# A change to a kernel

A Trainium2 kernel in Tile for eight cores. Each change is traced through the code before it is run; then its result is given, and at the end why.

## The inputs

From the reference program:

~~~python
kernel_name = 'mk_conv_preact_d2_conv_nhwc768_28efdd'
~~~

The reference program's inputs, by name, type and shape, before any split over the cores:

~~~text
x: bfloat16 [4, 32, 32, 768]
L0_conv_Wqkv: bfloat16 [768, 2304]
L0_conv_Wproj: bfloat16 [768, 768]
L0_conv_bproj: bfloat16 [768]
L0_conv_rel_pos_h: bfloat16 [63, 64]
L0_conv_rel_pos_w: bfloat16 [63, 64]
L1_conv_qkv_w: bfloat16 [768, 2304]
L1_conv_qkv_b: bfloat16 [2304]
L1_conv_proj_w: bfloat16 [768, 768]
L1_conv_proj_b: bfloat16 [768]
L1_conv_rel_pos_h: bfloat16 [95, 64]
L1_conv_rel_pos_w: bfloat16 [95, 64]
~~~

## The kernel

This version passes the check below. Lines that stand in the diff are not repeated here, as marked.

~~~python
import concourse.bass as bass
import concourse.tile as tile
from concourse import mybir
BF = mybir.dt.bfloat16
HF = mybir.dt.float16
F32 = mybir.dt.float32
AF = mybir.ActivationFunctionType
OP = mybir.AluOpType
AX = mybir.AxisListType
GROUPS = [list(range(8))]
NSYNC = mybir.DependencyInfo(mybir.DependencyClass.NoSync, mybir.DependencyReason.DATA)
XW = 768 + 4
def input_shard_spec():
    return {}
def kernel(tc, ins, outs):
    nc = tc.nc
    x = ins["x"].rearrange("b h w c -> b (h w) c")
    out = outs[0].rearrange("b h w c -> b (h w) c")
    V, S, G, T, SP = nc.vector, nc.scalar, nc.gpsimd, nc.tensor, nc.sync
    pid = SP.partition_id()
    hsel = pid // 4
    gsel = pid % 4
    from contextlib import ExitStack
    es = ExitStack()
# ... lines 25 to 31 stand in the diff
        pp = P("pp", 6)
        sm = P("sm", 4)
        ps_s = es.enter_context(tc.psum_pool(name="ps_s", bufs=2))
        ps_o = es.enter_context(tc.psum_pool(name="ps_o", bufs=2))
        ps_m = es.enter_context(tc.psum_pool(name="ps_m", bufs=2))
        ident = cst.tile([128, 128], BF, name="ident")
        G.memset(ident[:], 0.0)
        G.affine_select(out=ident[:], in_=ident[:], compare_op=OP.not_equal, fill=1.0,
                        base=0, pattern=[[-1, 128]], channel_multiplier=1)
        identh = cst.tile([128, 128], HF, name="identh")
        V.tensor_copy(identh[:], ident[:])
        anti = cst.tile([128, 32], BF, name="anti")
        G.memset(anti[:], 0.0)
        for b in range(4):
            sl = anti[32 * b:32 * b + 32, :]
            G.affine_select(out=sl, in_=sl, compare_op=OP.not_equal, fill=1.0,
                            base=-31, pattern=[[1, 32]], channel_multiplier=1)
        gm = cst.tile([128, 128], F32, name="gm")
        G.memset(gm[:], 0.25)
        gmv = gm[:].rearrange("p (g r) -> p g r", r=4)
        G.affine_select(out=gmv, in_=gmv, compare_op=OP.is_ge, fill=0.0, base=0,
                        pattern=[[-4, 32], [0, 4]], channel_multiplier=1)
        G.affine_select(out=gmv, in_=gmv, compare_op=OP.is_ge, fill=0.0, base=3,
                        pattern=[[4, 32], [0, 4]], channel_multiplier=-1)
        mhalf = cst.tile([128, 1], F32, name="mhalf")
        G.memset(mhalf[:], -0.5)
        kx = [[cst.tile([128, 1024], HF, name=f"kx{b}{j}") for j in range(3)] for b in range(2)]
# ... lines 59 to 92 stand in the diff
                kh = kx[b][j][base:base + 32, :].rearrange("p (h w) -> p h w", h=32)
                kw = kx[b][j][base + 32:base + 64, :].rearrange("p (h w) -> p h w", h=32)
# ... lines 95 to 132 stand in the diff
                for c in range(6):
                    T.matmul(pt[:, 0:384], bvr[:, c, :], wp1[:, c, n * 384:n * 384 + 384],
                             start=(c == 0), stop=False)
                T.matmul(pt[:, 0:384], ones[:], pbr[:, n * 384:n * 384 + 384], start=False, stop=True)
                V.tensor_copy(bout[:, n * 384:n * 384 + 384], pt[:, 0:384])
        def gn_coeffs(me):
            pt = ps_m.tile([128, 2], F32, name="m")
            T.matmul(pt[:], gm[:], me, start=True, stop=True)
# ... lines 141 to 176 stand in the diff
            res["xn"] = xn
            yield 0
        def prep1(xr, res):
# ... lines 180 to 190 stand in the diff
        def qkv(slot, wq, bias, rel, res, both=False):
# ... lines 192 to 278 stand in the diff
                sp = ps_s.tile([128, 2, 512], F32, name="s")
                for u in range(2):
                    kt = 2 * kp + u
# ... lines 282 to 296 stand in the diff
            for n, (hf, head, kp) in enumerate(units):
                if kp == 0:
                    po = ps_o.tile([128, 4, 65], F32, name="o")
                pr = pp.tile([128, 2, 512], BF, name="pr")
                S.activation(pr[:], sps.pop(n)[:], AF.Exp)
                if n + 2 < 24:
                    scores(n + 2)
                filler(n)
                for u in range(2):
                    kt = 2 * kp + u
                    for qs in range(4):
                        m = T.matmul(po[:, qs, :], pr[:, u, qs * 128:qs * 128 + 128],
                                     vx[slot][:, kt, head, :],
                                     start=(kt == 0 and qs == 0), stop=(kt == 7), skip_group_check=True)
                        if kt == 0:
                            if qs == 0:
                                first = m
                            else:
                                tc.add_manual_dep(m.ins, first.ins.name, NSYNC, reason="bank clear first")
                if kp == 3:
                    rc = sm.tile([128, 4, 1], F32, name="rc")
# ... lines 318 to 332 stand in the diff
                pt = ps_m.tile([128, 6, 128], HF, name="m")
# ... lines 334 to 345 stand in the diff
                for c in range(6):
                    T.matmul(pt[:], wpv[:, c, :, j], oT[:, c, :, :], start=(c == 0), stop=(c == 5),
                             skip_group_check=True)
                    if c == 0:
                        for i in range(2):
# ... lines 351 to 357 stand in the diff
                src = x1own[step][:, i, :, :].rearrange("p j q -> p (j q)")
                V.tensor_copy(xs[:, 4 * i:4 * i + 4, 0:768], src.unsqueeze(1).to_broadcast([128, 4, 768]))
                st = sm.tile([128, 2, 6], F32, name="bnst1")
                for hh in range(2):
# ... lines 362 to 422 stand in the diff
~~~

## The check

Each version is built for the chip and then run in the instruction-level simulator with its race detector on. The run must end, and the outputs must be finite and agree with the reference within bounds. A version can fail by a data race, a semaphore race, a deadlock, NaN or inf, wrong values, a read of memory that it has not written, or a refusal by the build. The simulator fills memory that was never written with NaN and refuses most reads of bytes that still belong to an earlier tile. Tile gives a tile its slot at its first write; tiles of one tag take their slots in the order in which the code first writes them, while other ready work may be reordered; a deadlock over slots is found when the kernel is built.

## Change 1, to the kernel above

~~~diff
--- before.py
+++ after.py
@@ -25,7 +25,7 @@
     with es:
         P = lambda name, bufs=1: es.enter_context(tc.sbuf_pool(name=name, bufs=bufs))
         cst = P("cst")
-        xin = P("xin", 8)
+        xin = P("xin", 4)
         xtp = P("xtp", 2)
         big = P("big", 2)
         one = P("one", 1)
@@ -59,34 +59,39 @@
         vx = [cst.tile([128, 8, 3, 65], HF, name=f"vx{b}") for b in range(2)]
         def load_x(step):
             ts = []
-            for t in range(8):
-                tl = xin.tile([128, 768], BF, name="xtok")
-                SP.dma_start(out=tl[:], in_=x[bass.ds(hsel * 2 + step, 1), t * 128:(t + 1) * 128, :]
-                             .rearrange("b p c -> (b p) c"))
+            for t in range(4):
+                tl = xin.tile([128, 2, 768], BF, name="xtok")
+                SP.dma_start(out=tl[:], in_=x[bass.ds(hsel * 2 + step, 1), t * 256:(t + 1) * 256, :]
+                             .rearrange("b (a p) c -> (b p) a c", p=128))
                 ts.append(tl)
             return ts
-        def load_w(layer, w, b):
+        def load_w(layer, w):
             wq = cst.tile([128, 6, 576], BF, name=f"wq{layer}", tag="wq")
             wv = w.rearrange("(p j) n -> p j n", j=6)
             for d, o, n in ((0, 0, 192), (192, 768 + 128, 64), (256, 768, 128), (384, 1536, 192)):
                 SP.dma_start(out=wq[:, :, d:d + n], in_=wv[:, :, bass.ds(gsel * 192 + o, n)])
-            bq = None
-            return wq, bq
-        xts = {}
-        xts[0] = load_x(0)
-        wq0, _ = load_w(0, ins["L0_conv_Wqkv"], None)
+            return wq
+        xts = {0: load_x(0)}
+        wq0 = load_w(0, ins["L0_conv_Wqkv"])
         def load_rel(layer, rh, rw):
             rt = []
             for nm, r in (("h", rh), ("w", rw)):
-                st = cst.tile([63, 128], BF, name=f"rst{layer}{nm}")
-                S.dma_start(out=st[:, 0:64], in_=r[0:63, :])
-                S.dma_start(out=st[:, 64:128], in_=r[0:63, :])
+                st = cst.tile([63, 64], BF, name=f"rst{layer}{nm}")
+                S.dma_start(out=st[:], in_=r[0:63, :])
+                tr = cst.tile([128, 64], BF, name=f"rt{layer}{nm}")
+                rt.append((st, tr))
+            return rt
+        def make_rel(rt):
+            for st, tr in rt:
                 pt = ps_m.tile([128, 64], BF, name="m")
-                T.transpose(pt[:, 0:63], st[:], ident[0:63, 0:63])
-                tr = cst.tile([128, 64], BF, name=f"rt{layer}{nm}")
+                for o in (0, 64):
+                    T.transpose(pt[o:o + 64, 0:63], st[:], ident[0:63, 0:63])
                 V.tensor_copy(tr[:, 0:63], pt[:, 0:63])
-                rt.append(tr)
-            return rt
+            return [tr for _, tr in rt]
+        rt0 = load_rel(0, ins["L0_conv_rel_pos_h"], ins["L0_conv_rel_pos_w"])
+        rt1 = load_rel(1, ins["L1_conv_rel_pos_h"], ins["L1_conv_rel_pos_w"])
+        bp0h = cst.tile([128, 6], BF, name="bp0h")
+        S.dma_start(out=bp0h[:], in_=ins["L0_conv_bproj"].rearrange("(p j) -> p j", j=6))
         for b in range(2):
             for j in range(3):
                 base = 64 if j != 1 else 0
@@ -95,38 +100,34 @@
                 G.tensor_copy(kh, anti[base:base + 32, :].unsqueeze(2).to_broadcast([32, 32, 32]))
                 G.tensor_copy(kw, anti[base + 32:base + 64, :].unsqueeze(1).to_broadcast([32, 32, 32]))
             G.memset(vx[b][:, :, :, 64:65], 1.0)
-        rel0 = load_rel(0, ins["L0_conv_rel_pos_h"], ins["L0_conv_rel_pos_w"])
-        rel1 = load_rel(1, ins["L1_conv_rel_pos_h"], ins["L1_conv_rel_pos_w"])
+        bb = ins["L1_conv_qkv_b"][:]
+        bvh = cst.tile([128, 6], BF, name="bvh")
+        pbr = cst.tile([1, 768], BF, name="pbr")
+        b1h = cst.tile([128, 3], BF, name="b1h")
+        b1 = cst.tile([128, 3], F32, name="b1")
+        bp0 = cst.tile([128, 6], F32, name="bp0")
+        ones = cst.tile([1, 128], BF, name="ones")
+        bvr = cst.tile([128, 6, 128], BF, name="bvr")
+        bout = cst.tile([128, 768], F32, name="bout")
         wp0 = cst.tile([128, 6, 768], BF, name="wp0", tag="wp")
-        SP.dma_start(out=wp0[:], in_=ins["L0_conv_Wproj"].rearrange("(c p) n -> p c n", p=128))
-        bp0h = cst.tile([128, 6], BF, name="bp0h")
-        S.dma_start(out=bp0h[:], in_=ins["L0_conv_bproj"].rearrange("(p j) -> p j", j=6))
-        bp0 = cst.tile([128, 6], F32, name="bp0")
-        V.tensor_copy(bp0[:], bp0h[:])
-        xres = [[None, None], [None, None]]
-        for s in range(2):
-            for i in range(2):
-                tl = cst.tile([128, 768], BF, name=f"xres{s}{i}")
-                SP.dma_start(out=tl[:], in_=x[2 * i + s, bass.ds(pid * 128, 128), :])
-                xres[s][i] = tl
-        b1h = cst.tile([128, 3], BF, name="b1h")
-        bb = ins["L1_conv_qkv_b"][:]
-        col = lambda o, n: bb[bass.ds(gsel * 192 + o, n)].unsqueeze(1)
-        SP.dma_start(out=b1h[:, 0:1], in_=col(0, 128))
-        SP.dma_start(out=b1h[0:64, 1:2], in_=col(128, 64))
-        SP.dma_start(out=b1h[64:128, 1:2], in_=col(768 + 128, 64))
-        SP.dma_start(out=b1h[:, 2:3], in_=col(768, 128))
-        b1 = cst.tile([128, 3], F32, name="b1")
-        V.tensor_copy(b1[:], b1h[:])
-        bvh = cst.tile([128, 6], BF, name="bvh")
-        S.dma_start(out=bvh[:], in_=bb[1536:2304].rearrange("(c p) -> p c", p=128))
-        pbr = cst.tile([1, 768], BF, name="pbr")
-        S.dma_start(out=pbr[:], in_=ins["L1_conv_proj_b"][:].unsqueeze(0))
-        ones = cst.tile([1, 128], BF, name="ones")
-        V.memset(ones[:], 1.0)
-        bvr = cst.tile([128, 6, 128], BF, name="bvr")
-        V.tensor_copy(bvr[:], bvh[:].unsqueeze(2).to_broadcast([128, 6, 128]))
-        bout = cst.tile([128, 768], F32, name="bout")
+        xres = [[cst.tile([128, 768], BF, name=f"xres{s}{i}") for i in range(2)] for s in range(2)]
+        def load_rest():
+            SP.dma_start(out=wp0[:], in_=ins["L0_conv_Wproj"].rearrange("(c p) n -> p c n", p=128))
+            V.tensor_copy(bp0[:], bp0h[:])
+            for s in range(2):
+                for i in range(2):
+                    SP.dma_start(out=xres[s][i][:], in_=x[2 * i + s].rearrange("(q s p) c -> q s p c", s=8, p=16)
+                                 [:, bass.ds(pid, 1), :, :])
+            col = lambda o, n: bb[bass.ds(gsel * 192 + o, n)].unsqueeze(1)
+            SP.dma_start(out=b1h[:, 0:1], in_=col(0, 128))
+            SP.dma_start(out=b1h[0:64, 1:2], in_=col(128, 64))
+            SP.dma_start(out=b1h[64:128, 1:2], in_=col(768 + 128, 64))
+            SP.dma_start(out=b1h[:, 2:3], in_=col(768, 128))
+            SP.dma_start(out=bvh[:], in_=bb[1536:2304].rearrange("(c p) -> p c", p=128))
+            SP.dma_start(out=pbr[:], in_=ins["L1_conv_proj_b"][:].unsqueeze(0))
+            V.tensor_copy(b1[:], b1h[:])
+            V.memset(ones[:], 1.0)
+            V.tensor_copy(bvr[:], bvh[:].unsqueeze(2).to_broadcast([128, 6, 128]))
         def make_bout():
             for n in range(2):
                 pt = ps_m.tile([128, 512], F32, name="m")
@@ -141,36 +142,31 @@
             g = sm.tile([128, 2], F32, name="gg")
             V.tensor_copy(g[:], pt[:])
             var = sm.tile([128, 1], F32, name="gvar")
-            V.tensor_tensor(var[:], g[:, 0:1], g[:, 0:1], OP.mult)
-            V.tensor_tensor(var[:], g[:, 1:2], var[:], OP.subtract)
+            V.scalar_tensor_tensor(var[:], g[:, 0:1], g[:, 0:1], g[:, 1:2], OP.mult, OP.subtract)
+            V.tensor_scalar(var[:], var[:], -1.0, 1e-5, OP.mult, OP.add)
             rs = sm.tile([128, 2], F32, name="grs")
-            V.tensor_scalar(var[:], var[:], 1e-5, None, OP.add)
             G.tensor_tensor(rs[:, 0:1], var[:], mhalf[:], OP.pow)
             V.tensor_scalar(rs[:, 1:2], g[:, 0:1], rs[:, 0:1], -1.0, OP.mult, OP.mult)
             return rs
-        def mean_e2(dst, agg):
-            V.tensor_copy(dst[:, 0:1], agg[:, 0:1])
-            sq = sm.tile([128, 1], F32, name="gsq")
-            V.tensor_tensor(sq[:], agg[:, 0:1], agg[:, 0:1], OP.mult)
-            V.tensor_tensor(dst[:, 1:2], agg[:, 1:2], sq[:], OP.add)
+        def to_e2(ag):
+            V.scalar_tensor_tensor(ag[:, 1:2], ag[:, 0:1], ag[:, 0:1], ag[:, 1:2], OP.mult, OP.add)
         def prep0(step, res):
             xT = one.tile([128, 6, 1024], BF, name="xT", tag="shr")
             st = sm.tile([128, 16, 6], F32, name="bnst")
             for t in range(8):
-                tl = xts[step][t]
                 pt = ps_m.tile([128, 6, 128], BF, name="m")
-                tv = tl[:].rearrange("q (p j) -> q p j", j=6)
+                tv = xts[step][t // 2][:, t % 2, :].rearrange("q (p j) -> q p j", j=6)
                 for j in range(6):
                     T.transpose(pt[:, j, :], tv[:, :, j], ident[:])
-                S.copy(xT[:, :, t * 128:(t + 1) * 128], pt[:])
+                ts = slice(t * 128, t * 128 + 128)
+                S.copy(xT[:, :, ts], pt[:])
                 for hh in range(2):
-                    V.bn_stats(st[:, 2 * t + hh, :], pt[:, 3 * hh:3 * hh + 3, :].rearrange("p a b -> p (a b)"))
-                yield 400
+                    V.bn_stats(st[:, 2 * t + hh, :], xT[:, 3 * hh:3 * hh + 3, ts])
+                yield 700
             ag = sm.tile([128, 2], F32, name="bnag")
             V.bn_aggr(ag[:], st[:].rearrange("p a b -> p (a b)"))
-            me = sm.tile([128, 2], F32, name="me")
-            mean_e2(me, ag)
-            rs = gn_coeffs(me[:])
+            to_e2(ag)
+            rs = gn_coeffs(ag[:])
             xn = xtp.tile([128, 6, 1024], HF, name="xn")
             for j in range(6):
                 V.tensor_scalar(xn[:, j, :], xT[:, j, :], rs[:, 0:1], rs[:, 1:2], OP.mult, OP.add)
@@ -180,11 +176,11 @@
             me8 = xr[:, :, 768:XW].bitcast(F32)
             me = sm.tile([128, 2], F32, name="me")
             V.tensor_reduce(me[:], me8.rearrange("p r k -> p k r"), axis=AX.X, op=OP.add)
-            V.tensor_scalar(me[:], me[:], 0.125, None, OP.mult)
             rs = gn_coeffs(me[:])
             xn = xtp.tile([128, 6, 1024], HF, name="xn")
             for j in range(6):
-                V.tensor_scalar(xn[:, j, :].rearrange("p (r q) -> p r q", r=8), xr[:, :, j * 128:(j + 1) * 128],
+                V.tensor_scalar(xn[:, j, :].rearrange("p (q r s) -> p q r s", q=8, r=8),
+                                xr[:, :, j * 128:(j + 1) * 128].rearrange("p r (q s) -> p q r s", q=8),
                                 rs[:, 0:1], rs[:, 1:2], OP.mult, OP.add)
             res["xn"] = xn
             yield 0
@@ -192,87 +188,96 @@
             xn = res["xn"]
             q = big.tile([128, 3, 1024], HF, name="qx")
             k0, k1, k2 = kx[slot]
-            cnt = [0]
-            def ev(dst, src, col, p0, p1, sc):
-                cnt[0] += 1
-                if bias is None and both and cnt[0] % 2:
-                    if sc is None:
-                        S.copy(dst, src)
+            turn = [0]
+            def copy(on_act, dst, src, bcol=None, sc=None):
+                if on_act:
+                    if bcol is None:
+                        S.activation(dst, src, AF.Copy, scale=1.0 if sc is None else sc)
                     else:
-                        S.activation(dst, src, AF.Copy, scale=sc)
-                elif bias is None:
+                        S.activation(dst, src, AF.Identity, bias=bcol, scale=1.0 if sc is None else sc)
+                elif bcol is None:
                     if sc is None:
                         V.tensor_copy(dst, src)
                     else:
                         V.tensor_scalar(dst, src, sc, None, OP.mult)
+                elif sc is None:
+                    V.tensor_scalar(dst, src, bcol, None, OP.add)
                 else:
-                    bcol = bias[p0:p1, col:col + 1]
-                    if sc is None:
-                        V.tensor_scalar(dst, src, bcol, None, OP.add)
-                    else:
-                        V.tensor_scalar(dst, src, bcol, sc, OP.add, OP.mult)
-            def proj(lhs, hf, evs):
+                    V.tensor_scalar(dst, src, bcol, sc, OP.add, OP.mult)
+            def act_turn():
+                turn[0] += 1
+                return both and turn[0] % 2 == 1
+            def proj(c0, hf, evs):
                 pt = ps_m.tile([128, 512], F32, name="m")
                 for j in range(6):
-                    T.matmul(pt[:], lhs(j), xn[:, j, hf * 512:hf * 512 + 512], start=(j == 0), stop=(j == 5))
+                    T.matmul(pt[:], wq[:, j, c0:c0 + 128], xn[:, j, hf * 512:hf * 512 + 512],
+                             start=(j == 0), stop=(j == 5))
+                oa = act_turn() and bias is None
                 for dst, p0, p1, col, sc in evs:
-                    ev(dst, pt[p0:p1, :], col, p0, p1, sc)
-            wqf = wq
+                    copy(oa, dst, pt[p0:p1, :], None if bias is None else bias[p0:p1, col:col + 1], sc)
+                return 1600
+            def vtile(t):
+                pt = ps_m.tile([128, 192], F32, name="m")
+                for j in range(6):
+                    T.matmul(pt[:], xn[:, j, t * 128:(t + 1) * 128], wq[:, j, 384:576], start=(j == 0), stop=(j == 5))
+                copy(act_turn(), vx[slot][:, t, :, 0:64], pt[:].rearrange("p (h d) -> p h d", h=3))
+                return 620
+            hsl = lambda hf: slice(hf * 512, hf * 512 + 512)
             for hf in range(2):
-                hs = slice(hf * 512, hf * 512 + 512)
-                proj(lambda j: wqf[:, j, 0:128], hf,
-                     [(q[0:64, 0, hs], 0, 64, 0, None), (q[64:128, 2, hs], 64, 128, 0, None)])
-                yield 1580
+                hs = hsl(hf)
+                yield proj(0, hf, [(q[0:64, 0, hs], 0, 64, 0, None), (q[64:128, 2, hs], 64, 128, 0, None)])
             for hf in range(2):
-                hs = slice(hf * 512, hf * 512 + 512)
-                proj(lambda j: wqf[:, j, 256:384], hf,
-                     [(k0[0:64, hs], 0, 64, 2, 0.125), (k1[64:128, hs], 64, 128, 2, 0.125)])
-                yield 1580
-            for hf in range(2):
-                hs = slice(hf * 512, hf * 512 + 512)
-                proj(lambda j: wqf[:, j, 128:256], hf,
-                     [(q[0:64, 1, hs], 0, 64, 1, None), (k2[0:64, hs], 64, 128, 1, 0.125)])
-                yield 1580
+                hs = hsl(hf)
+                yield proj(128, hf, [(q[0:64, 1, hs], 0, 64, 1, None), (k2[0:64, hs], 64, 128, 1, 0.125)])
             rh, rw = rel
-            for b in range(4):
+            def rel_e(b):
                 pe = ps_m.tile([128, 2, 256], F32, name="m")
-                po = ps_m.tile([128, 2, 256], F32, name="m") if b % 2 == 0 else po
                 for i in range(8):
                     a = 8 * b + i
                     T.matmul(pe[64:96, :, i * 32:i * 32 + 32], rh[0:64, a:a + 32],
                              q[0:64, 0:2, a * 32:a * 32 + 32], start=True, stop=True, skip_group_check=True)
                     T.matmul(pe[96:128, :, i * 32:i * 32 + 32], rw[0:64, a:a + 32],
                              q[0:64, 0:2, a::32], start=True, stop=True, skip_group_check=True)
-                    oi = (b % 2)
-                    T.matmul(po[0:32, oi, i * 32:i * 32 + 32], rh[64:128, a:a + 32],
+                oa = act_turn()
+                copy(oa, q[64:96, 0:2, b * 256:b * 256 + 256], pe[64:96, :, :])
+                for e in range(2):
+                    copy(oa, q[96:128, e, :].rearrange("p (h w) -> p w h", w=32)[:, 8 * b:8 * b + 8, :],
+                         pe[96:128, e, :].rearrange("p (w h) -> p w h", w=8))
+                return 900
+            def rel_o(c):
+                po = ps_m.tile([128, 512], F32, name="m")
+                for i in range(16):
+                    a = 16 * c + i
+                    T.matmul(po[0:32, i * 32:i * 32 + 32], rh[64:128, a:a + 32],
                              q[64:128, 2, a * 32:a * 32 + 32], start=True, stop=True, skip_group_check=True)
-                    T.matmul(po[32:64, oi, i * 32:i * 32 + 32], rw[64:128, a:a + 32],
+                    T.matmul(po[32:64, i * 32:i * 32 + 32], rw[64:128, a:a + 32],
                              q[64:128, 2, a::32], start=True, stop=True, skip_group_check=True)
-                V.tensor_copy(q[64:96, 0:2, b * 256:b * 256 + 256], pe[64:96, :, :])
-                for e in range(2):
-                    V.tensor_copy(q[96:128, e, :].rearrange("p (h w) -> p w h", w=32)[:, 8 * b:8 * b + 8, :],
-                                  pe[96:128, e, :].rearrange("p (w h) -> p w h", w=8))
-                if b % 2 == 1:
-                    c = b // 2
-                    V.tensor_copy(q[0:32, 2, c * 512:c * 512 + 512], po[0:32, :, :].rearrange("p a b -> p (a b)"))
-                    V.tensor_copy(q[32:64, 2, :].rearrange("p (h w) -> p w h", w=32)[:, 16 * c:16 * c + 16, :],
-                                  po[32:64, :, :].rearrange("p a (w h) -> p (a w) h", h=32))
-                yield 500
-            for t in range(8):
-                pt = ps_m.tile([128, 192], F32, name="m")
-                for j in range(6):
-                    T.matmul(pt[:], xn[:, j, t * 128:(t + 1) * 128], wq[:, j, 384:576], start=(j == 0), stop=(j == 5))
-                if both and t % 2:
-                    S.copy(vx[slot][:, t, :, 0:64], pt[:].rearrange("p (h d) -> p h d", h=3))
-                else:
-                    V.tensor_copy(vx[slot][:, t, :, 0:64], pt[:].rearrange("p (h d) -> p h d", h=3))
-                yield 600
+                oa = act_turn()
+                copy(oa, q[0:32, 2, c * 512:c * 512 + 512], po[0:32, :])
+                copy(oa, q[32:64, 2, :].rearrange("p (h w) -> p w h", w=32)[:, 16 * c:16 * c + 16, :],
+                     po[32:64, :].rearrange("p (w h) -> p w h", h=32))
+                return 900
+            yield rel_e(0)
+            yield proj(256, 0, [(k0[0:64, hsl(0)], 0, 64, 2, 0.125), (k1[64:128, hsl(0)], 64, 128, 2, 0.125)])
+            yield rel_e(1)
+            yield proj(256, 1, [(k0[0:64, hsl(1)], 0, 64, 2, 0.125), (k1[64:128, hsl(1)], 64, 128, 2, 0.125)])
+            yield rel_e(2)
+            yield vtile(0)
+            yield vtile(1)
+            yield rel_e(3)
+            yield vtile(2)
+            yield vtile(3)
+            yield rel_o(0)
+            yield vtile(4)
+            yield vtile(5)
+            yield rel_o(1)
+            yield vtile(6)
+            yield vtile(7)
             res["q"] = q
-        def attention(slot, q, fill=None, quota=0.0, skip=0):
+        def attention(slot, q, fill=None, hook=None):
             on = big.tile([128, 8, 192], HF, name="on")
             units = [(hf, head, kp) for hf in range(2) for head in range(3) for kp in range(4)]
             sps = {}
-            owed = [0.0]
             def scores(n):
                 hf, head, kp = units[n]
                 qi = (0, 2, 1)[head]
@@ -282,15 +287,22 @@
                     T.matmul(sp[:, u, :], kx[slot][head][:, kt * 128:kt * 128 + 128],
                              q[:, qi, hf * 512:hf * 512 + 512], start=True, stop=True)
                 sps[n] = sp
+            st = dict(until=0, quota=0.0, owed=0.0)
             def filler(n):
-                if fill is None or n < skip:
+                if fill is None or n < st["until"]:
                     return
-                owed[0] += quota
-                while owed[0] > 0:
+                st["owed"] += st["quota"]
+                while st["owed"] >= 0:
                     c = next(fill, None)
                     if c is None:
                         return
-                    owed[0] -= c
+                    if isinstance(c, tuple):
+                        st["until"], st["quota"] = c
+                        if n < st["until"]:
+                            st["owed"] = 0.0
+                            return
+                    else:
+                        st["owed"] -= c
             scores(0)
             scores(1)
             po = first = None
@@ -318,15 +330,21 @@
                     V.reciprocal(rc[:], po[:, :, 64:65])
                     V.tensor_tensor(on[:, 4 * hf:4 * hf + 4, head * 64:head * 64 + 64], po[:, :, 0:64],
                                     rc[:].to_broadcast([128, 4, 64]), OP.mult)
+                    if head == 2 and hook is not None:
+                        hook(on, hf)
             for c in (fill or ()):
                 pass
             return on
-        def a2a(src, dst, f):
-            with tc.collective(replica_groups=GROUPS, shared_outs=[dst[:]], sems=1) as cc:
-                inc = cc.remote_dma_broadcast_einops(dst[:], src[:], remote_sem=cc.sems[0],
-                                                     rearrange="R p S f -> S p R f")
-                cc.wait_inc(cc.sems[0], inc, acquire=[dst[:]])
-        def out_T(onr):
+        def a2a(src, dst, pattern):
+            with tc.collective(replica_groups=GROUPS, shared_outs=[dst], sems=1) as cc:
+                inc = cc.remote_dma_broadcast_einops(dst, src, remote_sem=cc.sems[0], rearrange=pattern)
+                cc.wait_inc(cc.sems[0], inc, acquire=[dst])
+        x1own = [cst.tile([128, 2, 6, 128], HF, name=f"x1own{s}") for s in range(2)]
+        def send0(on):
+            onr = big.tile([128, 8, 192], HF, name="onr")
+            a2a(on[:], onr[:], "R (S p) q f -> S (q p) R f")
+            return onr
+        def finish0(step, onr, res):
             oT = big.tile([128, 6, 2, 128], HF, name="oT")
             for i in range(2):
                 src = onr[:, 4 * i:4 * i + 4, :].rearrange("p r f -> p (r f)")
@@ -334,12 +352,7 @@
                 for c in range(6):
                     T.transpose(pt[:, c, :], src[:, c * 128:c * 128 + 128], identh[:])
                 V.tensor_copy(oT[:, :, i, :], pt[:])
-            return oT
-        x1own = [cst.tile([128, 2, 6, 128], HF, name=f"x1own{s}") for s in range(2)]
-        def finish0(step, on, res):
-            onr = big.tile([128, 8, 192], HF, name="onr")
-            a2a(on, onr, 192)
-            oT = out_T(onr)
+                yield 500
             wpv = wp0[:].rearrange("p c (q j) -> p c q j", j=6)
             for j in range(6):
                 pt = ps_m.tile([128, 2, 128], F32, name="m")
@@ -351,7 +364,7 @@
                             T.matmul(pt[:, i, :], xres[step][i][:].rearrange("q (p j) -> q p j", j=6)[:, :, j],
                                      ident[:], start=False, stop=False, skip_group_check=True)
                 V.tensor_scalar(x1own[step][:, :, j, :], pt[:], bp0[:, j:j + 1], None, OP.add)
-                yield 1000
+                yield 950
             xsi = one.tile([128, 8, XW], mybir.dt.uint16, name="xs")
             xs = xsi[:].bitcast(HF)
             for i in range(2):
@@ -362,61 +375,90 @@
                     V.bn_stats(st[:, hh, :], src[:, hh * 384:hh * 384 + 384])
                 ag = sm.tile([128, 2], F32, name="bnag")
                 V.bn_aggr(ag[:], st[:].rearrange("p a b -> p (a b)"))
-                me = sm.tile([128, 2], F32, name="mes")
-                mean_e2(me, ag)
-                V.tensor_copy(xs[:, 4 * i:4 * i + 4, 768:XW].bitcast(F32), me[:].unsqueeze(1).to_broadcast([128, 4, 2]))
+                to_e2(ag)
+                V.tensor_scalar(xs[:, 4 * i:4 * i + 4, 768:XW].bitcast(F32),
+                                ag[:].unsqueeze(1).to_broadcast([128, 4, 2]), 0.125, None, OP.mult)
             xri = big.tile([128, 8, XW], mybir.dt.uint16, name="xr")
-            a2a(xsi, xri, XW)
+            a2a(xsi[:], xri[:], "R p S f -> S p R f")
             res["xr"] = xri[:].bitcast(HF)
             yield 0
-        def finish1(step, on):
-            onr = big.tile([128, 8, 192], HF, name="onr")
-            a2a(on, onr, 192)
-            oT = out_T(onr)
-            y = big.tile([128, 2, 768], BF, name="y")
+        def send1(on, hf):
+            onr = big.tile([64, 8, 192], HF, name="onr1")
+            a2a(on[:, 4 * hf:4 * hf + 4, :], onr[:], "R (S p) q f -> S (q p) R f")
+            return onr
+        def finish1(step, hf, onr):
+            oT = big.tile([128, 6, 128], HF, name="oT1")
+            pt = ps_m.tile([128, 6, 128], HF, name="m")
             for i in range(2):
-                for n in range(2):
-                    pt = ps_m.tile([128, 384], F32, name="m")
-                    pv = pt[:].rearrange("q (p j) -> q p j", j=6)
-                    for c in range(6):
-                        T.matmul(pt[:], oT[:, c, i, :], wp1[:, c, n * 384:n * 384 + 384], start=(c == 0),
-                                 stop=(c == 5), skip_group_check=True)
-                        if c == 0:
-                            for j in range(6):
-                                T.matmul(pv[:, :, j], x1own[step][:, i, j, :], identh[:, 64 * n:64 * n + 64],
-                                         start=False, stop=False, skip_group_check=True)
-                    V.tensor_tensor(y[:, i, n * 384:n * 384 + 384], pt[:], bout[:, n * 384:n * 384 + 384], OP.add)
-                    yield 1700
-            yr = one.tile([128, 8, 2, 768], BF, name="yr", tag="shr")
+                src = onr[:, 4 * i:4 * i + 4, :].rearrange("p r f -> p (r f)")
+                for c in range(6):
+                    T.transpose(pt[:, c, 64 * i:64 * i + 64], src[:, c * 128:c * 128 + 128], identh[0:64, 0:64])
+            V.tensor_copy(oT[:], pt[:])
+            yield 900
+            y = big.tile([128, 768], BF, name="y")
+            for n in range(2):
+                pt = ps_m.tile([128, 384], F32, name="m")
+                pv = pt[:].rearrange("q (p j) -> q p j", j=6)
+                for c in range(6):
+                    T.matmul(pt[:], oT[:, c, :], wp1[:, c, n * 384:n * 384 + 384], start=(c == 0),
+                             stop=(c == 5), skip_group_check=True)
+                    if c == 0:
+                        for j in range(6):
+                            T.matmul(pv[:, :, j], x1own[step][:, :, j, 64 * hf:64 * hf + 64],
+                                     identh[:, 64 * n:64 * n + 64], start=False, stop=False, skip_group_check=True)
+                V.tensor_tensor(y[:, n * 384:n * 384 + 384], pt[:], bout[:, n * 384:n * 384 + 384], OP.add)
+                yield 1600
+            yr = big.tile([128, 8, 768], BF, name="yr")
             with tc.collective(replica_groups=GROUPS, shared_outs=[yr[:]], sems=1) as cc:
-                inc = cc.remote_dma_broadcast_einops(yr[:], y[:], remote_sem=cc.sems[0],
-                                                     repeat="R p i c -> S p R i c")
+                inc = cc.remote_dma_broadcast_einops(yr[:], y[:], remote_sem=cc.sems[0], repeat="R p c -> S p R c")
                 cc.wait_inc(cc.sems[0], inc, acquire=[yr[:]])
             for i in range(2):
-                (SP if i == 0 else S).dma_start(
-                    out=out[2 * i + step].rearrange("(t p) c -> p t c", p=128), in_=yr[:, :, i, :])
+                dst = out[2 * i + step].rearrange("(q s p) c -> q p s c", s=8, p=16)
+                for q in range(4):
+                    SP.dma_start(out=dst[4 * hf + q], in_=yr[64 * i + 16 * q:64 * i + 16 * q + 16, :, :])
+            yield 0
         def run(g):
             for _ in g:
                 pass
-        def front0(step, res, both=False):
-            xts[step] = xts.get(step) or load_x(step)
-            yield from prep0(step, res)
-            yield from qkv(step, wq0, None, rel0, res, both)
-        def mid(step, on, res):
-            yield from finish0(step, on, res)
+        r0, r1, r2, r3 = {}, {}, {}, {}
+        got = {}
+        def first():
+            yield from prep0(0, r0)
+            r0["rel0"] = make_rel(rt0)
+            yield from qkv(0, wq0, None, r0["rel0"], r0, True)
+        def slot0():
+            xts[1] = load_x(1)
+            load_rest()
+            r0["rel1"] = make_rel(rt1)
+            yield (0, 1100)
+            yield from prep0(1, r1)
+            yield from qkv(1, wq0, None, r0["rel0"], r1)
+        def slot12(step, onr, res):
+            yield (4, 1400)
+            yield from finish0(step, onr, res)
+            yield (17, 2200)
             yield from prep1(res["xr"], res)
-            yield from qkv(step, wq1, b1, rel1, res)
-        def late(step, on):
+            yield from qkv(step, wq1, b1, r0["rel1"], res)
+        def slot3():
+            yield (1, 900)
             make_bout()
-            yield 1500
-            yield from finish1(step, on)
-        r0, r1, r2, r3 = {}, {}, {}, {}
-        run(front0(0, r0, True))
-        on0 = attention(0, r0["q"], front0(1, r1), 900)
-        wq1, _ = load_w(1, ins["L1_conv_qkv_w"], None)
-        on1 = attention(1, r1["q"], mid(0, on0, r2), 1500, 6)
+            yield 2000
+            yield from finish1(0, 0, got[2, 0])
+            yield from finish1(0, 1, got[2, 1])
+            yield (16, 900)
+            yield from finish1(1, 0, got[3, 0])
+        run(first())
+        on0 = attention(0, r0["q"], slot0())
+        onr0 = send0(on0)
+        wq1 = load_w(1, ins["L1_conv_qkv_w"])
+        on1 = attention(1, r1["q"], slot12(0, onr0, r2))
+        onr1 = send0(on1)
         wp1 = cst.tile([128, 6, 768], BF, name="wp1", tag="wp")
         SP.dma_start(out=wp1[:], in_=ins["L1_conv_proj_w"].rearrange("(c p) n -> p c n", p=128))
-        on2 = attention(0, r2["q"], mid(1, on1, r3), 1500, 6)
-        on3 = attention(1, r3["q"], late(0, on2), 900, 8)
-        run(finish1(1, on3))
+        def hook(step):
+            def f(on, hf):
+                got[step, hf] = send1(on, hf)
+            return f
+        attention(0, r2["q"], slot12(1, onr1, r3), hook(2))
+        attention(1, r3["q"], slot3(), hook(3))
+        run(finish1(1, 1, got[3, 1]))
~~~

### Trace

1. Hunks in order.
- `xin` goes from 8 slots to 4. `load_x` fills [128, 2, 768] tiles with 256 tokens each.
- `load_w` returns only `wq`. `load_rel` loads [63, 64], and `make_rel` transposes it twice into halves of an `m` bank.
- `load_rest` gathers the late loads. `xres` takes tokens as (q s p).
- `gn_coeffs`, `to_e2`, `prep0` and `prep1` get new statistics arithmetic and a new token order.
- `qkv` is split into `proj`, `vtile`, `rel_e` and `rel_o`.
- `attention` gets tuple-driven filler and a `hook`.
- `a2a` takes a pattern. `send1` and `finish1` work per half, with new `big` tags `onr1` [64,8,192], `oT1` [128,6,128] and `yr` [128,8,768]. `y` is halved, and `yr` leaves `one`/`shr`.
- The driver uses `first`, `slot0`, `slot12`, `slot3`.

2. Does the input still arrive correctly? Tile t of `prep0` reads `xts[step][t // 2][:, t % 2, :]`. For t=0 that is tile 0 with a=0, tokens 0..127; t=5 is tile 2 with a=1, tokens 512+128..767; t=7 is tile 3 with a=1, tokens 896..1023. Each matches `ts = slice(t * 128, t * 128 + 128)`. `load_x(1)` reuses 4 slots whose readers, the transposes of `prep0(0)`, were all written by `run(first())`. No slot cycle arises.

3. Does `make_rel` cover what it reads? `pt[o:o + 64, 0:63]` with o=0 and 64 writes all 128 partitions, columns 0..62. `V.tensor_copy(tr[:, 0:63], pt[:, 0:63])` reads exactly those. Matmuls read `rh[0:64, a:a + 32]` with a ≤ 31, so column 62 is the last.

4. Statistics. `var = g0*g0 - g1`, then `* -1 + 1e-5`, gives E2 - mean² + eps. `to_e2` gives mean² + var in column 1. The sender multiplies by 0.125, and the receiver sums 8 ranks without its old 0.125, so the scale is unchanged. `bn_stats` now takes a 3-D [128, 3, 128] view of `xT`. That is 384 elements, but the Trainium skill does not say whether the builder accepts such a view, so this stays a small open risk.

5. Token order. A core owns tokens q*128 + pid*16 + p. In `"R (S p) q f -> S (q p) R f"`, source partition S*16+p and tile q land at partition q*16+p of core S. `xres` uses `(q s p)` with s=8, p=16, sliced at pid, which is the same order. `prep1` writes `(q r s)` from `xr[:, r, j*128 + q*16 + s]`, token q*128 + r*16 + s. The orders agree. The DMA into `xres[s][i][:]` pairs [128,768] with [8,1,16,768]. Both hold 98304 elements, but whether the builder takes differing ranks is not shown.

6. `qkv` dependencies. `rel_e(0)` reads `q[0:64, 0:2, a::32]`, so it needs both halves of chunks 0 and 1. `proj(0, …)` and `proj(128, …)` for hf 0 and 1 come earlier and write them. `rel_o` reads `q[64:128, 2, …]`, also from `proj(0, …)`. Row tiles: `rel_e` contracts on partitions 0..63 and `rel_o` on 64..127, each into its own `m` tile, so two row tiles never share a live bank. `rel_o` covers 16*32 = 512 columns, one bank.

7. Can the fillers deadlock on `onr1` (2 slots)? Third use is `got[3, 0]`, sent by the hook at n=11 of the last attention, and needs the readers of `got[2, 0]`. Trace of `owed` in `slot3`:
- n=0: the tuple sets until=1, quota=900.
- n=1: 900, `make_bout`, -1100.
- n=3: 700, transposes of `finish1(0, 0)`, -200.
- n=4 and n=5: its two `y` halves.
- n=7: its collective, then transposes of `finish1(0, 1)`.
- n=12: second collective, then the tuple with until=16.

The reader is written at n=3, before n=11. `got[3, 1]` at n=23 needs `got[2, 1]`, read at n=7. `got[3, 0]` is looked up only after the resume at n=16, so the name exists. This question closes.

8. Does `send1` send finished data? The hook sits after the `V.tensor_tensor(on[...])` for head 2, at n=11 and 23. Heads 0 and 1 of that half came earlier. Tile orders the read of `on[:, 4 * hf:4 * hf + 4, :]`.

9. PSUM: `ps_s` takes 2 × 2 banks, `ps_o` 2 and `ps_m` 2, which makes 8. No change.

10. SBUF space: `big` gains three tags at 2 slots each while `one` shrinks. Bytes per partition, each tile rounded to 32:
- `cst`: ident, identh, anti, gm, mhalf 1120; kx 12288; vx 2 × 3136 = 6272; wq 6912; rst and rt 1024; bp0h, bvh, b1h, b1, bp0 160; pbr 1536; ones 256; bvr 1536; bout 3072; wp 9216; xres 6144; x1own 6144. Sum 55680.
- `xin`: 4 × 3072 = 12288.
- `xtp`: 2 × 12288 = 24576.
- `big`: qx 6144, on 3072, onr 3072, oT 3072, xr 12352, onr1 3072, oT1 1536, y 1536, yr 12288; sum 46144, twice 92288.
- `one`: xT 12288 + xs 12352 = 24640.
- `pp`: 6 × 2048 = 12288.
- `sm`: bnst 384, bnst1 64, and bnag, gg, gvar, grs, me, rc 192; 640 × 4 = 2560.

Total 224320.

11. What is the limit? The Trainium skill's SBUF page gives 224 KiB active per partition on trn2, less 16 KiB of DMA-descriptor scratch: about 208 KiB. The total is about 11 KiB over.

12. Does the same count agree with the passing kernel? Old `cst` is 56192 (rst at 256 each) and `xin` 8 × 1536 = 12288. Old `big` is 2 × (6144+3072+3072+3072+12352+3072) = 61568. Old `one` is 24576 + 12352 = 36928, since `yr` [128,8,2,768] sets the size of `shr`. `xtp` is 24576, `pp` 12288 and `sm` 2816. The total of 206656 fits with about 6,200 to spare. The change adds 30720 to `big`, returns 12288 from `one`, and saves 512 in `cst` and 256 in `sm`: net +17664, which reproduces 224320.

13. Could slots be shared across these tags? The 64-partition `onr1` still reserves its bytes on all partitions. Every pool is entered through `es` and stays open to the end, and the new tiles have their own names without a shared `tag`. Nothing printed overlays them.

14. Weighing: data movement, token order, filler schedule and PSUM trace cleanly. The allocation is over by about 11 KiB on every schedule, and is met before anything runs. The open operand-shape questions would also fall at the build. The forecast is a refusal by the build for lack of SBUF space. The remaining doubt is whether the builder really withholds the full 16 KiB, since 224320 would fit under 229376.

Verdict before the run: the build refuses it (chance of passing: 12 in 100).

### Result

The version was refused by the build.

~~~text
AssertionError: matmul: the stationary operand (lhsT) lowers to [[1536, 128], [768, 2], [1, 64]], which must be a [K, M] pattern with exactly one free dimension (got 3 dims including the partition dim); slice or rearrange lhsT so its free dims merge (the compiler back end: "RHS AP can only have one free dimension")
~~~

## Trying a fix

The message rejects a stationary operand with two free dimensions, steps 768 and 1, counts 2 and 64. `x1own[step]` is [128, 2, 6, 128], 1536 elements per row. `x1own[step][:, :, j, 64 * hf:64 * hf + 64]` in `finish1` keeps two batch rows 6 * 128 = 768 apart but only 64 of each row's tokens, so they cannot merge. The change's half-by-half residual matmul set this off; the old slice at one `i` had one free dimension. A repair can use one stationary block per `i`. Its output rows are 64 * i to 64 * i + 63, the columns that `oT` gives that batch. Re-laying `x1own` would touch its writer and statistics too. The other printed stationary slices have one free dimension. Steps 10 and 11 also leave an overrun of about 11 KiB, so `yr` should share `xr`'s two slots.

~~~diff
--- before.py
+++ after.py
@@ -405,9 +405,11 @@
                     if c == 0:
                         for j in range(6):
-                            T.matmul(pv[:, :, j], x1own[step][:, :, j, 64 * hf:64 * hf + 64],
-                                     identh[:, 64 * n:64 * n + 64], start=False, stop=False, skip_group_check=True)
+                            for i in range(2):
+                                T.matmul(pv[64 * i:64 * i + 64, :, j], x1own[step][:, i, j, 64 * hf:64 * hf + 64],
+                                         identh[:, 64 * n:64 * n + 64], start=False, stop=False,
+                                         skip_group_check=True)
                 V.tensor_tensor(y[:, n * 384:n * 384 + 384], pt[:], bout[:, n * 384:n * 384 + 384], OP.add)
                 yield 1600
-            yr = big.tile([128, 8, 768], BF, name="yr")
+            yr = big.tile([128, 8, 768], BF, name="yr", tag="xr")
             with tc.collective(replica_groups=GROUPS, shared_outs=[yr[:]], sems=1) as cc:
                 inc = cc.remote_dma_broadcast_einops(yr[:], y[:], remote_sem=cc.sems[0], repeat="R p c -> S p R c")
~~~

Each new stationary slice is [128, 64] with one free dimension, and its output starts at partition 0 or 64 inside the bank that the `c == 0` matmul has written. Sharing the `xr` tag removes 24576 bytes, giving 199744 against about 212,800, and both `xr` tiles are first written before any `yr`, with readers independent of `yr`. The three-dimensional `bn_stats` input and races in the new collectives remain unproven, but a pass is more likely than not. Chance of passing: 72 in 100.

The patched version passed the check.

The pass confirms one `lhsT` per `i` and that `yr` can share `xr`'s two slots; the patched version was not run on a chip. It cures the fault. It spends twelve residual matmuls per `n` where the change had six, and gives up `yr`'s own slots, so the first `yr` also waits for the last use of an `xr` tile. Neither of the patch's two edits was run alone, so the need for the `yr` edit is not proven.

## Why change 1 failed

The deciding rule is the message's own: a matmul's stationary operand is a [K, M] pattern whose free dimensions merge into one. It is asserted when the matmul is built, before any value or schedule matters. Before the change the residual in `finish1` read `x1own[step][:, i, j, :]`, one run of 128 elements with `i` fixed. Splitting the work by `hf` instead of by `i` removed that protection.

On a chip. The build refuses this version, so no program exists and nothing reaches a chip.

The trace in hindsight. The refusal was forecast, but for a wrong cause: steps 10 to 13 decided it on SBUF space. No step examined the `lhsT` of the residual matmul in `finish1`.

Step 14 is false: its forecast is a refusal "for lack of SBUF space", while the message names a matmul operand. Its "open operand-shape questions" were only the `bn_stats` view and the `xres` DMA; the patched version keeps both and passes, so both are accepted.

The byte sums recount to 224320 against about 212,800. Whether that would also be refused was not run. The patched version lacks the excess: `yr` shares the `xr` slots of `big`, giving 224320 − 24576 = 199744.

To carry over. When a change re-slices a matmul's stationary operand, write out its [step, count] pairs from the tile's declared shape and check that the free dims merge into one. Do this for every new lhsT, even after another cause for refusal has been found.
